# Decayed memory read, then a gated MLP plus product-key experts

A Trainium2 kernel in Tile, and a series of changes to it. Each change is traced through the code, then its result is given.

Each batch of T rows is held as four 128-row tiles: `attend`, `attend1` and `attend2` normalise them, apply a decayed memory on the tensor engine and leave the residual `y` in the `x` slots and the normalised `h` in its own. `select` and `choose` pick experts per token, `fetch` gathers 8 direct and 3 chunk table rows per tile with indirect DMAs from `nc.gpsimd`, `mlp` and `down` form the gated MLP in the PSUM tile `acc`, and `experts` adds the expert sums into `y` and stores it. `sequence(b)` interleaves these calls so that a tile is fetched one step before the previous tile's `experts`, and the next batch's memory stage runs beside them. Tile derives the order from data dependencies, from the slot counts of each tag and from the one bank of `look`, which `fetch` and `experts` share. A run-time flag starts `left_over` for expert entries beyond the capacity `CAP`.

## The inputs

The reference program's inputs, by name, type and shape:

~~~text
L0_attn_out: float32 [8, 512, 256]
L0_attn_W_write: float32 [256, 256]
L0_attn_W_read: float32 [256, 256]
L0_attn_decay: float32 []
L0_attn_log_alpha: float32 []
L0_ffn_Wq: float32 [512, 256]
L0_ffn_keys: float32 [4, 128, 2, 64]
L0_ffn_down_embed: float32 [4096, 256]
L0_ffn_up_embed: float32 [4096, 256]
L0_ffn_Wg: float32 [1024, 256]
L0_ffn_Wu: float32 [1024, 256]
L0_ffn_Wd: float32 [256, 1024]
~~~

## The kernel

This version passes the check below.

~~~python
from contextlib import ExitStack
import concourse.bass as bass
import concourse.tile as tile
from concourse import mybir
from concourse.masks import make_identity
from concourse._compat import with_exitstack
F32 = mybir.dt.float32
F32R = mybir.dt.float32r
F16 = mybir.dt.float16
BF16 = mybir.dt.bfloat16
U32 = mybir.dt.uint32
U16 = mybir.dt.uint16
AF = mybir.ActivationFunctionType
ALU = mybir.AluOpType
AX = mybir.AxisListType
PSUM = bass.MemoryType.PSUM
P = 128
EPS = 1e-5
TOPK = 8
NDIR = 8
NCH = 3
NSET = 8
NROW = 17
NDVE = 7
LAST_NDVE = (7, 6, 5, 3)
LOW = -3.0e38
STARTS = (0, 8, 16, 24, 26, 27, 28, 29)
NPAIR = 30
RANK, EXP, PROB, FIRST, NMETA = 0, 32, 64, 96, 97
@with_exitstack
def memory_then_peer_ffn(
    ctx: ExitStack,
    tc: tile.TileContext,
    x_in: bass.AP,
    w_write: bass.AP,
    w_readT: bass.AP,
    rates: bass.AP,
    w_q: bass.AP,
    keysT: bass.AP,
    table: bass.AP,
    w_gT: bass.AP,
    w_uT: bass.AP,
    w_dT: bass.AP,
    out: bass.AP,
):
    nc = tc.nc
    B, T, D = x_in.shape
    G, N, KEYS = keysT.shape
    H = G // 2
    E = table.shape[0]
    INTER = w_gT.shape[1]
    NT = T // P
    NC = D // P
    NI = INTER // P
    HK = H * TOPK
    TH = NT * H
    GH = H * KEYS
    CAP = NCH * P
    XLIM = E // KEYS
    const = ctx.enter_context(tc.tile_pool(name="const", bufs=1))
    one = ctx.enter_context(tc.tile_pool(name="one", bufs=1))
    two = ctx.enter_context(tc.tile_pool(name="two", bufs=2))
    three = ctx.enter_context(tc.tile_pool(name="three", bufs=3))
    rows = ctx.enter_context(tc.tile_pool(name="rows", bufs=NROW))
    ps_t = ctx.enter_context(tc.tile_pool(name="ps_t", bufs=1, space=PSUM))
    ps_s = ctx.enter_context(tc.tile_pool(name="ps_s", bufs=1, space=PSUM))
    ps_m = ctx.enter_context(tc.tile_pool(name="ps_m", bufs=2, space=PSUM))
    ps_a = ctx.enter_context(tc.tile_pool(name="ps_a", bufs=2, space=PSUM))
    ps_e = ctx.enter_context(tc.tile_pool(name="ps_e", bufs=1, space=PSUM))
    dram = ctx.enter_context(tc.tile_pool(name="dram", bufs=1, space=bass.MemoryType.DRAM))
    def ctile(name, shape, dt=F32):
        return const.tile(shape, dt, tag=name, name=name)
    xs = {}
    def load_x(b):
        xs[b] = []
        for i in range(NT):
            t = two.tile([P, D], F32, tag="x", name=f"x_{b}_{i}", bufs=10)
            nc.sync.dma_start(out=t, in_=x_in[b, i * P : (i + 1) * P, :])
            xs[b].append(t)
    rate = ctile("rate", [P, 2])
    nc.scalar.dma_start(out=rate, in_=rates[0].partition_broadcast(P))
    alpha = ctile("alpha", [P, 1])
    load_x(0)
    mhalf = ctile("mhalf", [P, NT])
    nc.gpsimd.memset(mhalf, -0.5)
    ident = ctile("ident", [P, P])
    make_identity(nc, ident)
    ident_b = ctile("ident_b", [P, P], BF16)
    nc.vector.tensor_copy(ident_b, ident)
    minus = ctile("minus", [P, P], F32R)
    nc.vector.tensor_scalar(minus, ident, -1.0, None, ALU.mult)
    lg = ctile("lg", [P, 1])
    nc.scalar.activation(lg, rate[:, 0:1], AF.Sigmoid)
    ln = nc.scalar.activation(lg, lg, AF.Ln)
    mask = ctile("mask", [P, T])
    with tc.issue_after(ln.ins):
        nc.scalar.activation(alpha, rate[:, 1:2], AF.Exp)
    kq = [ctile(f"kq{s}", [P, NC, G * KEYS], F32R) for s in "hl"]
    wc = [ctile(f"wc{s}", [P, NC, D], F32R) for s in "hl"]
    wg = [ctile(f"wg{s}", [P, NC, INTER], F32R) for s in "hl"]
    wu = [ctile(f"wu{s}", [P, NC, INTER], F32R) for s in "hl"]
    wd = ctile("wd", [P, NI, D])
    last = ctile("last", [P, 2 * D])
    def split(dst, at, src, eng=nc.vector):
        hi, lo = dst[0][at], dst[1][at]
        first = nc.scalar.copy(hi, src)
        return first, eng.tensor_tensor(lo, src, hi.bitcast(F32), ALU.subtract)
    def behind(instructions):
        stack = ExitStack()
        for ins in instructions:
            stack.enter_context(tc.issue_after(ins.ins))
        return stack
    def staged(name, parts, outer, inner, pool, tag):
        t = pool.tile([P, outer * inner], F32, tag=tag, name=name)
        return t[:parts].rearrange("p (a b) -> p a b", b=inner)
    ww_sb = staged("ww_sb", P, NC, D, rows, "row")
    wr_sb = staged("wr_sb", P, NC, D, rows, "row")
    ky_sb = staged("ky_sb", N, G, KEYS, one, "hot")
    prep = one.tile([P, NI, T], F32, tag="gT", name="prep").rearrange("p a b -> p (a b)")
    wg_sb, wu_sb = (
        prep[:, k * NC * INTER : (k + 1) * NC * INTER].rearrange("p (a b) -> p a b", b=INTER)
        for k in range(2)
    )
    wq_sb = wd[:N].rearrange("p a b -> p (a b)")[:, : G * D].rearrange("p (a b) -> p a b", b=D)
    nc.sync.dma_start(out=ww_sb, in_=w_write.rearrange("(c p) d -> p c d", p=P))
    nc.sync.dma_start(out=wr_sb, in_=w_readT.rearrange("(c p) d -> p c d", p=P))
    nc.sync.dma_start(out=wq_sb, in_=w_q.rearrange("(g n) d -> n g d", n=N))
    nc.sync.dma_start(out=ky_sb, in_=keysT.rearrange("g n k -> n g k"))
    nc.sync.dma_start(out=wg_sb, in_=w_gT.rearrange("(c p) f -> p c f", p=P))
    nc.sync.dma_start(out=wu_sb, in_=w_uT.rearrange("(c p) f -> p c f", p=P))
    nc.sync.dma_start(out=last, in_=table[E - 1].partition_broadcast(P))
    def prepare_memory():
        for c in range(NC):
            pool, tag = ((ps_s, "s"), (ps_e, "hp"))[c % 2]
            ps = pool.tile([P, 512], F32, tag=tag, name=f"wc_ps_{c}")
            for m in range(NC):
                nc.tensor.matmul(
                    ps[:, :D], lhsT=ww_sb[:, m, c * P : (c + 1) * P], rhs=wr_sb[:, m, :],
                    start=(m == 0), stop=(m == NC - 1),
                )
            wa = two.tile([P, D], F32, tag="sim", name=f"wa_{c}")
            nc.vector.tensor_scalar(wa, ps[:, :D], alpha, None, ALU.mult)
            split(wc, (slice(None), c, slice(None)), wa)
    def prepare_keys():
        for c in range(NC):
            for s in range(2):
                ps = ps_m.tile([P, 512], F32, tag="m", name=f"kq_ps_{c}_{s}")
                for h in range(H):
                    g = s * H + h
                    nc.tensor.matmul(
                        ps[:, h * KEYS : (h + 1) * KEYS],
                        lhsT=wq_sb[:, g, c * P : (c + 1) * P], rhs=ky_sb[:, g, :],
                        start=True, stop=True,
                    )
                split(kq, (slice(None), c, slice(s * GH, (s + 1) * GH)), ps[:, :GH])
        nc.sync.dma_start(out=wd, in_=w_dT.rearrange("(c p) d -> p c d", p=P))
    def prepare_mlp():
        for k in range(0, INTER, 512):
            for c in range(NC):
                sl = (slice(None), c, slice(k, k + 512))
                for dst, src in ((wg, wg_sb), (wu, wu_sb)):
                    nc.scalar.copy(dst[0][sl], src[sl])
                    nc.gpsimd.tensor_tensor(
                        dst[1][sl], src[sl], dst[0][sl].bitcast(F32), ALU.subtract)
    starts = ctile("starts", [P, TOPK, TH], U16)
    iota_i = ctile("iota_i", [P, TOPK, TH], U16)
    iota_e = ctile("iota_e", [P, HK, NT], U16)
    again = ctile("again", [P, NT, HK], F16)
    before = ctile("before", [P, P])
    place = ctile("place", [P, CAP], F16)
    turn = ctile("turn", [P, NCH])
    halfs = ctile("halfs", [P, B * NT])
    mids = ctile("mids", [P, B * NT])
    pair = ctile("pair", [P, TH, 32])
    at_xy = [ctile(f"at{k}", [P, 1 + 2 * TOPK, TH], U16) for k in range(2)]
    metas = [ctile(f"meta{k}", [P, NT, NMETA]) for k in range(2)]
    def small_constants():
        nc.gpsimd.iota(
            mask, pattern=[[1, T]], base=-1, channel_multiplier=-1,
            allow_small_or_imprecise_dtypes=True,
        )
        nc.vector.tensor_scalar_max(mask, mask, 0.0)
        nc.scalar.activation(mask, mask, AF.Exp, scale=lg)
        nc.gpsimd.affine_select(
            out=mask, in_=mask, pattern=[[1, T]], base=-1, channel_multiplier=-1,
            compare_op=ALU.is_ge, fill=0.0,
        )
        for i, st in enumerate(STARTS):
            nc.gpsimd.memset(starts[:, i, :], st)
        nc.gpsimd.iota(iota_i, pattern=[[1, TOPK], [0, TH]], base=0, channel_multiplier=0)
        nc.gpsimd.iota(iota_e, pattern=[[1, HK], [0, NT]], base=0, channel_multiplier=0)
        nc.gpsimd.memset(again, 1.0)
        nc.gpsimd.memset(again[:, :, 0:1], 0.0)
        nc.gpsimd.memset(before, 1.0)
        nc.gpsimd.affine_select(
            out=before, in_=before, pattern=[[1, P]], base=-1, channel_multiplier=-1,
            compare_op=ALU.is_ge, fill=0.0,
        )
        nc.gpsimd.iota(
            place, pattern=[[1, CAP]], base=0, channel_multiplier=0,
            allow_small_or_imprecise_dtypes=True,
        )
        nc.gpsimd.iota(
            turn, pattern=[[P, NCH]], base=1, channel_multiplier=1,
            allow_small_or_imprecise_dtypes=True,
        )
        nc.gpsimd.memset(pair, LOW)
        for t in at_xy:
            nc.gpsimd.memset(t[:, 0:1, :], 0)
    meta_dram = dram.tile([B * NT, P, NMETA], F32, tag="meta_dram", name="meta_dram")
    h_dram = dram.tile([B * NT, P, D], F32, tag="h_dram", name="h_dram")
    look = ps_e.tile([P, 512], F32, tag="look", name="look")
    look_m = look[:, : NCH * NMETA].rearrange("p (c n) -> p c n", c=NCH)
    look_t = look[:, NCH * NMETA + 1 :].bitcast(BF16)[:, :CAP]
    def mm3(ps, pairs_, start=True, stop=True):
        n = len(pairs_)
        for k, (a, b) in enumerate(pairs_):
            for q, (u, w) in enumerate(((0, 0), (0, 1), (1, 0))):
                nc.tensor.matmul(
                    ps, lhsT=a[u], rhs=b[w],
                    start=start and k == 0 and q == 0, stop=stop and k == n - 1 and q == 2,
                )
    def part(t, *at):
        return tuple(x[at] for x in t)
    ALL = slice(None)
    def norm_tile(src, name):
        stats = two.tile([P, 6], F32, tag="stats", name=f"stats_{name}", bufs=4)
        mv = two.tile([P, 2], F32, tag="mv", name=f"mv_{name}", bufs=4)
        rstd = two.tile([P, 1], F32, tag="rstdt", name=f"rstd_{name}", bufs=4)
        bias = two.tile([P, 1], F32, tag="biast", name=f"bias_{name}", bufs=4)
        nc.vector.bn_stats(stats, src)
        nc.vector.bn_aggr(mv, stats)
        nc.vector.tensor_scalar(rstd, mv[:, 1:2], EPS, None, ALU.add)
        nc.vector.tensor_scalar(bias, mv[:, 0:1], -1.0, None, ALU.mult)
        nc.gpsimd.tensor_tensor(rstd, rstd, mhalf[:, 0:1], ALU.pow)
        done = nc.gpsimd.tensor_tensor(bias, bias, rstd, ALU.mult)
        return rstd, bias, done
    def norm(src, name, total=None, by_pool=False):
        var = two.tile([P, NT], F32, tag="var", name=f"var_{name}")
        bias = two.tile([P, NT], F32, tag="bias", name=f"bias_{name}")
        rstd = two.tile([P, NT], F32, tag="rstd", name=f"rstd_{name}")
        neg = two.tile([P, NT], F32, tag="neg", name=f"neg_{name}")
        root = D ** -0.5
        if total is None:
            for i in range(NT):
                junk = one.tile([P, D], BF16, tag="junka", name=f"junkm_{name}_{i}")
                nc.scalar.activation(
                    junk, src[i], AF.Copy, scale=-root / D, accum_out=neg[:, i : i + 1])
        else:
            nc.vector.tensor_scalar(neg, total, -root / D, None, ALU.mult)
        for i in range(NT):
            junk = one.tile([P, D], BF16, tag="junka", name=f"junkv_{name}_{i}")
            nc.scalar.activation(
                junk, src[i], AF.Square, scale=root, bias=neg[:, i : i + 1],
                accum_out=var[:, i : i + 1])
        nc.vector.tensor_scalar(var, var, EPS, None, ALU.add)
        if by_pool:
            nc.gpsimd.tensor_tensor(rstd, var, mhalf, ALU.pow)
        else:
            tmp = two.tile([P, NT], F32, tag="tmp", name=f"tmp_{name}")
            nc.vector.tensor_scalar(
                rstd.bitcast(U32), var.bitcast(U32), 1, None, ALU.logical_shift_right)
            nc.vector.tensor_scalar(
                rstd.bitcast(U32), rstd.bitcast(U32), -1.0, float(0x5F3759DF), ALU.mult, ALU.add)
            nc.vector.tensor_scalar(var, var, -0.5, None, ALU.mult)
            for _ in range(3):
                nc.vector.tensor_tensor(tmp, rstd, rstd, ALU.mult)
                nc.vector.tensor_tensor(tmp, tmp, var, ALU.mult)
                nc.vector.scalar_tensor_tensor(rstd, tmp, 1.5, rstd, ALU.add, ALU.mult)
        nc.vector.scalar_tensor_tensor(bias, neg, 1.0 / root, rstd, ALU.mult, ALU.mult)
        return rstd, bias
    def chain(b, k, name):
        if name.startswith("tr_o") and b:
            turns = ((ps_t, "t"),)
        elif b:
            turns = ((ps_t, "t"), (ps_s, "s"), (ps_m, "m"), (ps_m, "m"))
        else:
            turns = ((ps_t, "t"), (ps_a, "a"), (ps_a, "a"))
        pool, tag = turns[k % len(turns)]
        return pool.tile([P, 512], F32, tag=tag, name=name)
    def transposed(src, dst, at, name):
        for c in range(NC):
            ps = chain(int(name[1:]), c, f"tr_{name}_{c}")
            at_c = (ALL, c, slice(at, at + T))
            def turn_tile(i):
                return nc.tensor.matmul(
                    ps[:, i * P : (i + 1) * P], lhsT=src[i][:, c * P : (c + 1) * P], rhs=ident,
                    is_transpose=True, start=(i == 0), stop=(i == NT - 1))
            with behind([turn_tile(0)]):
                for i in range(1, NT):
                    turn_tile(i)
            nc.scalar.copy(dst[0][at_c], ps)
            nc.tensor.matmul(
                ps, lhsT=minus, rhs=dst[0][at_c], start=False, stop=True, skip_group_check=True)
            nc.scalar.copy(dst[1][at_c], ps)
    def transposed_tile(src, dst, at, ps, name):
        t = ps[:, : NC * P]
        for c in range(NC):
            nc.tensor.transpose(t[:, c * P : (c + 1) * P], src[:, c * P : (c + 1) * P], ident)
        return split(dst, (ALL, ALL, slice(at, at + P)), t.rearrange("p (c t) -> p c t", c=NC))
    state = {}
    def attend_first():
        x = xs.pop(0)
        o = one.tile([P, NT, D], F32, tag="o", name="o_0")
        oT = [one.tile([P, NC, T + 2], F32R, tag=f"oT{s}", name=f"oT{s}_0") for s in "hl"]
        for t in oT:
            nc.vector.memset(t[:, :, 0:2].bitcast(F32), 0.0)
        sums = []
        for i in range(NT):
            rstd, bias, normed = norm_tile(x[i], f"a0_{i}")
            nc.scalar.activation(o[:, i, :], x[i], AF.Identity, scale=rstd, bias=bias)
            ps = chain(0, i, f"tr_o0_{i}")
            done = transposed_tile(o[:, i, :], oT, 2 + i * P, ps, f"o0_{i}")
        state[0] = dict(y=x, oT=oT)
        with behind([normed]):
            small_constants()
            for i in range(NT):
                nc.gpsimd.tensor_tensor(x[i], x[i], o[:, i, :], ALU.add)
        return done
    def attend2_first():
        y, v, sT = (state[0][k] for k in ("y", "v", "sT"))
        h = [two.tile([P, D], F32, tag="h", name=f"h_0_{i}", bufs=7) for i in range(NT)]
        hT = [one.tile([P, NC, T], F32R, tag=f"hT{s}", name=f"hT{s}_0") for s in "hl"]
        state[0] = dict(y=y, h=h, hT=hT)
        state[0]["best"] = one.tile([P, 2, TH, TOPK], F32, tag="best", name="best_0")
        def read(i):
            ps = chain(0, i, f"r_ps_0_{i}")
            for j in range(i + 1):
                nc.tensor.matmul(
                    ps[:, :D], lhsT=sT[j][:, (i - j) * P : (i - j + 1) * P], rhs=v[:, j, :],
                    start=(j == 0), stop=(j == i),
                )
            nc.vector.tensor_tensor(y[i], ps[:, :D], y[i], ALU.add)
            rstd, bias, _ = norm_tile(y[i], f"f0_{i}")
            nc.scalar.activation(h[i], y[i], AF.Identity, scale=rstd, bias=bias)
            nc.sync.dma_start(out=h_dram[i], in_=h[i])
        def turn_over(i):
            ps = ps_m.tile([P, 512], F32, tag="m", name=f"tr_h0_{i}")
            return transposed_tile(h[i], hT, i * P, ps, f"h0_{i}")
        for i in range(NT):
            read(i)
        turn_over(0)
        select(0, 0)
        turn_over(1)
        select(0, 1)
        turn_over(2)
        return turn_over(3)
    def attend(b):
        x = xs.pop(b)
        o = one.tile([P, NT, D], F32, tag="o", name=f"o_{b}")
        rstd, bias = norm(x, f"a{b}", by_pool=b > 0)
        rstd1 = two.tile([P, NT], F32, tag="rstd1", name=f"rstd1_{b}")
        nc.vector.tensor_scalar(rstd1, rstd, 1.0, None, ALU.add)
        for i in range(NT):
            nc.scalar.activation(
                o[:, i, :], x[i], AF.Identity, scale=rstd[:, i : i + 1], bias=bias[:, i : i + 1]
            )
        oT = [one.tile([P, NC, T + 2], F32R, tag=f"oT{s}", name=f"oT{s}_{b}") for s in "hl"]
        for t in oT:
            nc.vector.memset(t[:, :, 0:2].bitcast(F32), 0.0)
        transposed([o[:, i, :] for i in range(NT)], oT, 2, f"o{b}")
        for i in range(NT):
            nc.scalar.activation(
                x[i], x[i], AF.Identity, scale=rstd1[:, i : i + 1], bias=bias[:, i : i + 1]
            )
        state[b] = dict(y=x, oT=oT)
    def attend1(b):
        oT = state[b]["oT"]
        sT = []
        for j in range(NT):
            n = T - j * P
            w = max(n, 2 * P)
            ps = chain(b, j, f"s_ps_{b}_{j}")
            mm3(ps[:, :w], [
                (part(oT, ALL, c, slice(1 + j * P, 1 + (j + 1) * P)),
                 part(oT, ALL, c, slice(2 + T - w, 2 + T)))
                for c in range(NC)
            ])
            s = one.tile([P, n], F32, tag=f"s{j}", name=f"s_{b}_{j}")
            nc.vector.tensor_tensor(s, ps[:, w - n : w], mask[:, :n], ALU.mult)
            sT.append(s)
        v = one.tile([P, NT, D], F32, tag="o", name=f"v_{b}")
        for i in range(NT):
            ps = chain(b, i, f"v_ps_{b}_{i}")
            mm3(ps[:, :D], [
                (part(oT, ALL, c, slice(2 + i * P, 2 + (i + 1) * P)), part(wc, ALL, c, ALL))
                for c in range(NC)
            ])
            nc.scalar.copy(v[:, i, :], ps[:, :D])
        state[b].update(v=v, sT=sT)
    def attend2(b):
        y, v, sT = (state[b][k] for k in ("y", "v", "sT"))
        total = two.tile([P, NT], F32, tag="total", name=f"total_{b}")
        for i in range(NT):
            ps = chain(b, i, f"r_ps_{b}_{i}")
            for j in range(i + 1):
                nc.tensor.matmul(
                    ps[:, :D], lhsT=sT[j][:, (i - j) * P : (i - j + 1) * P], rhs=v[:, j, :],
                    start=(j == 0), stop=(j == i),
                )
            nc.vector.scalar_tensor_tensor(
                y[i], ps[:, :D], 1.0, y[i], ALU.mult, ALU.add,
                accum_out=total[:, i : i + 1])
        h = [two.tile([P, D], F32, tag="h", name=f"h_{b}_{i}", bufs=7) for i in range(NT)]
        rstd, bias = norm(y, f"f{b}", total)
        for i in range(NT):
            nc.scalar.activation(
                h[i], y[i], AF.Identity, scale=rstd[:, i : i + 1], bias=bias[:, i : i + 1]
            )
        for i in range(NT):
            nc.sync.dma_start(out=h_dram[b * NT + i], in_=h[i])
        hT = [one.tile([P, NC, T], F32R, tag=f"hT{s}", name=f"hT{s}_{b}") for s in "hl"]
        transposed(h, hT, 0, f"h{b}")
        state[b] = dict(y=y, h=h, hT=hT)
        state[b]["best"] = one.tile([P, 2, TH, TOPK], F32, tag="best", name=f"best_{b}")
    def select(b, i):
        hT, best, ats = state[b]["hT"], state[b]["best"], at_xy[b % 2]
        for s in range(2):
            ps = ps_s.tile([P, 512], F32, tag="s", name=f"sim_ps_{b}_{i}_{s}")
            mm3(ps[:, :GH], [
                (part(hT, ALL, c, slice(i * P, (i + 1) * P)),
                 part(kq, ALL, c, slice(s * GH, (s + 1) * GH)))
                for c in range(NC)
            ])
            sim = two.tile([P, H, KEYS + TOPK], F32, tag="sim", name=f"sim_{b}_{i}_{s}")
            nc.scalar.copy(sim[:, :, 0:KEYS], ps[:, :GH].rearrange("p (h k) -> p h k", h=H))
            for hd in range(H):
                q = i * H + hd
                keys = sim[:, hd, 0:KEYS]
                if s == 0:
                    top, where = sim[:, hd, KEYS:], sim[:, hd, KEYS - XLIM :]
                else:
                    top, where = best[:, s, q, :], keys
                nc.vector.max(out=top, in_=keys)
                nc.vector.max_index(
                    out=ats[:, 1 + s * TOPK : 1 + (s + 1) * TOPK, q], in_max=top, in_values=where)
            if s == 0:
                nc.scalar.copy(best[:, s, i * H : (i + 1) * H, :], sim[:, :, KEYS:])
    def choose(b, lo, hi):
        st = state[b]
        n = f"{b}_{lo}"
        best, ats = st["best"], at_xy[b % 2]
        nt, nq = hi - lo, (hi - lo) * H
        qs, ts = slice(lo * H, hi * H), slice(lo, hi)
        meta = metas[b % 2]
        if lo == 0:
            st.update(
                meta=meta,
                pd=two.tile([P, NT, NDIR + 1], F32, tag="pd", name=f"pd_{b}"),
                di=two.tile([P, NDIR, NT], U32, tag="di", name=f"di_{b}"),
                half=halfs[:, b * NT : (b + 1) * NT],
                mid=mids[:, b * NT : (b + 1) * NT],
            )
        meta = meta[:, ts]
        bx, by = best[:, 0, qs], best[:, 1, qs]
        prs = pair[:, qs]
        def bc(ap, *shape):
            return ap.to_broadcast([P, *shape])
        nc.vector.tensor_tensor(
            prs[:, :, 0:8], bc(bx[:, :, 0:1], nq, 8), by[:, :, 0:8], ALU.add)
        nc.vector.tensor_tensor(
            prs[:, :, 8:12], bc(bx[:, :, 1:2], nq, 4), by[:, :, 0:4], ALU.add)
        nc.vector.tensor_tensor(
            prs[:, :, 16:32].rearrange("p q (i j) -> p q i j", i=2)[:, :, :, 0:2],
            bc(bx[:, :, 2:4].unsqueeze(3), nq, 2, 2), bc(by[:, :, 0:2].unsqueeze(2), nq, 2, 2), ALU.add)
        nc.vector.tensor_tensor(
            prs[:, :, 26:30], bx[:, :, 4:8], bc(by[:, :, 0:1], nq, 4), ALU.add)
        sc = one.tile([P, nq, TOPK], F32, tag="sc", name=f"sc_{n}")
        pk = two.tile([P, TOPK, nq], U16, tag="pk", name=f"pk_{n}")
        for q in range(nq):
            nc.vector.max(out=sc[:, q, :], in_=prs[:, q, 0:NPAIR])
            nc.vector.max_index(out=pk[:, :, q], in_max=sc[:, q, :], in_values=prs[:, q, 0:NPAIR])
        pa = one.tile([P, nq, TOPK], F32, tag="pa", name=f"pa_{n}")
        nc.vector.tensor_tensor(pa, sc, bc(sc[:, :, 0:1], nq, TOPK), ALU.subtract)
        nc.scalar.activation(pa, pa, AF.Exp)
        tot = two.tile([P, nq], F32, tag="tot", name=f"tot_{n}")
        nc.vector.tensor_reduce(tot, pa, AX.X, ALU.add)
        nc.vector.reciprocal(tot, tot)
        nc.vector.tensor_tensor(pa, pa, bc(tot.unsqueeze(2), nq, TOPK), ALU.mult)
        paf = pa.rearrange("p q k -> p (q k)").rearrange("p (t e) -> p t e", t=nt)
        jj = two.tile([P, TOPK, nq], U16, tag="jj", name=f"jj_{n}")
        nc.vector.tensor_scalar(jj, pk, 7, None, ALU.bitwise_and)
        nc.vector.scalar_tensor_tensor(jj, pk, float(STARTS[4]), jj, ALU.is_lt, ALU.mult)
        step = two.tile([P, TOPK, nq], F16, tag="step", name=f"step_{n}")
        nc.vector.tensor_tensor(step, ats[:, 1 : 1 + TOPK, qs], ats[:, 0:TOPK, qs], ALU.subtract)
        hot = one.tile([P, 2, TOPK, TOPK, nq], F16, tag="hot", name=f"hot_{n}")
        shape = (TOPK, TOPK, nq)
        nc.vector.tensor_tensor(
            hot[:, 0], bc(pk.unsqueeze(2), *shape), bc(starts[:, :, 0:nq].unsqueeze(1), *shape), ALU.is_ge)
        nc.vector.tensor_tensor(
            hot[:, 1], bc(jj.unsqueeze(2), *shape), bc(iota_i[:, :, 0:nq].unsqueeze(1), *shape), ALU.is_equal)
        nc.vector.tensor_tensor(hot[:, 0], hot[:, 0], bc(step.unsqueeze(1), *shape), ALU.mult)
        nc.vector.tensor_tensor(
            hot[:, 1], hot[:, 1], bc(ats[:, 1 + TOPK :, qs].unsqueeze(1), *shape), ALU.mult)
        hv = hot.rearrange("p s k i q -> p (s k) i q")
        nc.vector.tensor_tensor(hv[:, :, 0:4, :], hv[:, :, 0:4, :], hv[:, :, 4:8, :], ALU.add)
        nc.vector.tensor_tensor(hv[:, :, 0:2, :], hv[:, :, 0:2, :], hv[:, :, 2:4, :], ALU.add)
        xy = one.tile([P, 2, nq, TOPK], F32, tag="xy", name=f"xy_{n}")
        nc.vector.tensor_tensor(
            xy.rearrange("p s q k -> p s k q"), hot[:, :, :, 0, :], hot[:, :, :, 1, :], ALU.add)
        xyf = xy.rearrange("p s q k -> p s (q k)").rearrange("p s (t e) -> p s t e", t=nt)
        ex = meta[:, :, EXP : EXP + HK]
        nc.vector.scalar_tensor_tensor(ex, xyf[:, 0], float(KEYS), xyf[:, 1], ALU.mult, ALU.add)
        ex16 = one.tile([P, HK, nt], U16, tag="ex16", name=f"ex16_{n}")
        nc.vector.scalar_tensor_tensor(
            ex16.rearrange("p e t -> p t e"), xyf[:, 0], float(XLIM), ex, ALU.is_lt, ALU.mult)
        pin = meta[:, :, PROB : PROB + HK]
        nc.vector.scalar_tensor_tensor(pin, xyf[:, 0], float(XLIM), paf, ALU.is_lt, ALU.mult)
        nc.vector.tensor_tensor(paf, paf, pin, ALU.subtract)
        pd = st["pd"][:, ts]
        nc.vector.tensor_reduce(pd[:, :, 0], paf, AX.X, ALU.add)
        pe = two.tile([P, NDIR, nt], U16, tag="pe", name=f"pe_{n}")
        rest = one.tile([P, nt, HK], F32, tag="rest", name=f"rest_{n}")
        for i in range(nt):
            nc.vector.max(out=pd[:, i, 1:], in_=pin[:, i, :])
            nc.vector.max_index(out=pe[:, :, i], in_max=pd[:, i, 1:], in_values=pin[:, i, :])
            nc.vector.match_replace(
                out=rest[:, i, :], in_to_replace=pd[:, i, 1:], in_values=pin[:, i, :], imm_value=0.0)
        who = one.tile([P, NDIR, HK, nt], U16, tag="hot", name=f"who_{n}")
        shape = (NDIR, HK, nt)
        nc.vector.tensor_tensor(
            who, bc(pe.unsqueeze(2), *shape), bc(iota_e[:, :, 0:nt].unsqueeze(1), *shape), ALU.is_equal)
        nc.vector.tensor_tensor(who, who, bc(ex16.unsqueeze(1), *shape), ALU.mult)
        m = HK // 2
        while m > 1:
            nc.vector.tensor_tensor(who[:, :, 0:m], who[:, :, 0:m], who[:, :, m : 2 * m], ALU.add)
            m //= 2
        di = st["di"][:, :, ts]
        nc.vector.tensor_tensor(di, who[:, :, 0], who[:, :, 1], ALU.add)
        lt = rest
        nc.vector.tensor_scalar(lt, rest, 0.0, None, ALU.is_gt)
        cnt = one.tile([P, nt, HK], F32, tag="cnt", name=f"cnt_{n}")
        nc.vector.tensor_tensor_scan(
            cnt.rearrange("p t e -> p (t e)"), again[:, 0:nt].rearrange("p t e -> p (t e)"),
            lt.rearrange("p t e -> p (t e)"), 0.0, ALU.mult, ALU.add)
        nc.vector.tensor_tensor(meta[:, :, RANK : RANK + HK], cnt, lt, ALU.mult)
        many = cnt[:, :, HK - 1]
        ps = ps_t.tile([P, 512], F32, tag="t", name=f"first_ps_{n}")
        nc.tensor.matmul(ps[:, :nt], lhsT=before, rhs=many, start=True, stop=True)
        first = meta[:, :, FIRST]
        nc.scalar.copy(first, ps[:, :nt])
        half, mid = st["half"][:, ts], st["mid"][:, ts]
        nc.vector.tensor_scalar(half, many, -0.5, 0.5, ALU.mult, ALU.add)
        nc.vector.scalar_tensor_tensor(mid, first, -1.0, half, ALU.mult, ALU.add)
        nc.sync.dma_start(
            out=meta_dram[b * NT + lo : b * NT + hi].rearrange("t p n -> p t n"), in_=meta)
    def mlp(b, fs):
        st = state[b]
        hT = st["hT"]
        if "gT" not in st:
            st["gT"] = one.tile([P, NI, T], F32, tag="gT", name=f"gT_{b}")
        gT = st["gT"]
        for f in fs:
            gu = []
            for w, which in ((wg, "g"), (wu, "u")):
                ps = ps_m.tile([P, 512], F32, tag="m", name=f"{which}_ps_{b}_{f}")
                mm3(ps, [
                    (part(w, ALL, c, slice(f * P, (f + 1) * P)), part(hT, ALL, c, ALL))
                    for c in range(NC)
                ])
                gu.append(ps)
            nc.scalar.activation(gT[:, f, :], gu[0], AF.Silu)
            nc.vector.tensor_tensor(gT[:, f, :], gT[:, f, :], gu[1], ALU.mult)
    def row(idx, name):
        t = rows.tile([P, 2 * D], F32, tag="row", name=name)
        nc.gpsimd.indirect_dma_start(
            out=t, out_offset=None, in_=table,
            in_offset=bass.IndirectOffsetOnAxis(ap=idx, axis=0),
        )
        return t
    def fetch(b, i):
        st = state[b]
        n = f"{b}_{i}"
        hs = [three.tile([P, D], F32R, tag=f"hs{s}", name=f"hs{s}_{n}") for s in "hl"]
        split(hs, (ALL, ALL), st["h"][i], nc.gpsimd)
        du = [row(st["di"][:, r, i : i + 1], f"du_{n}_{r}") for r in range(NDIR)]
        off = one.tile([P, CAP], F16, tag="off", name=f"off_{n}")
        nc.scalar.activation(off, place, AF.Abs, bias=st["mid"][:, i : i + 1])
        nc.scalar.activation(off, off, AF.Relu, bias=st["half"][:, i : i + 1])
        own = two.tile([P, CAP], F32R, tag="own", name=f"own_{n}")
        nc.scalar.activation(own, off, AF.Relu, scale=-1.0, bias=1.0)
        for c in range(NCH):
            nc.tensor.matmul(
                look_m[:, c, :], lhsT=own[:, c * P : (c + 1) * P].bitcast(F32),
                rhs=st["meta"][:, i, :], start=True, stop=True)
        own_b = one.tile([P, CAP], BF16, tag="own_b", name=f"own_b_{n}")
        nc.scalar.activation(own_b, off, AF.Relu, scale=-1.0, bias=1.0)
        rk = two.tile([P, NCH], F32, tag="rk", name=f"rk_{n}")
        nc.vector.tensor_tensor(rk, turn, look_m[:, :, FIRST], ALU.subtract)
        its = one.tile([P, NCH, HK], F32, tag="its", name=f"its_{n}")
        nc.vector.tensor_tensor(
            its, look_m[:, :, RANK : RANK + HK], rk.unsqueeze(2).to_broadcast([P, NCH, HK]),
            ALU.is_equal)
        both = one.tile([P, NCH, 2, HK], F32, tag="both", name=f"both_{n}")
        nc.vector.tensor_tensor(
            both, look_m[:, :, EXP : EXP + 2 * HK].rearrange("p c (q e) -> p c q e", q=2),
            its.unsqueeze(2).to_broadcast([P, NCH, 2, HK]), ALU.mult)
        ep = two.tile([P, NCH, 2], F32, tag="ep", name=f"ep_{n}")
        nc.vector.tensor_reduce(ep, both, AX.X, ALU.add)
        ci = two.tile([P, NCH], U32, tag="ci", name=f"ci_{n}")
        nc.scalar.copy(ci, ep[:, :, 0])
        cu = [row(ci[:, c : c + 1], f"cu_{n}_{c}") for c in range(NCH)]
        st.setdefault(i, {}).update(du=du, cu=cu, own=own, own_b=own_b, ep=ep, hs=hs)
    def down(b, i):
        st = state[b]
        acc = ps_a.tile([P, D], F32, tag="a", name=f"acc_{b}_{i}")
        for f in range(NI):
            nc.tensor.matmul(
                acc, lhsT=st["gT"][:, f, i * P : (i + 1) * P], rhs=wd[:, f, :],
                start=(f == 0), stop=False)
        st.setdefault(i, {})["acc"] = acc
    def experts(b, i):
        st = state[b]
        my = st[i]
        y, h, pd = st["y"], st["h"], st["pd"]
        du, cu, own, own_b, ep, hs = (my[k] for k in ("du", "cu", "own", "own_b", "ep", "hs"))
        n = f"{b}_{i}"
        if "acc" not in my:
            down(b, i)
        acc = my["acc"]
        yi = y[i]
        w = two.tile([P, NDIR + 1], F32, tag="w", name=f"w_{n}")
        co = two.tile([P, NDIR + 1], F32, tag="co", name=f"co_{n}")
        wp = two.tile([P, NCH], F32, tag="wp", name=f"wp_{n}")
        def dot(r):
            junk = one.tile([P, D], BF16, tag="junkb", name=f"junk_{n}_{r}", bufs=2)
            dn = du[r - 1][:, 0:D] if r else last[:, 0:D]
            nc.vector.scalar_tensor_tensor(
                junk, dn, 1.0, h[i], ALU.mult, ALU.mult, accum_out=w[:, r : r + 1])
        def dot_chunk(c):
            hp = ps_e.tile([P, D], F32, tag="hp", name=f"hp_{n}_{c}")
            for q in range(2):
                nc.tensor.matmul(
                    hp, lhsT=own[:, c * P : (c + 1) * P], rhs=hs[q],
                    start=(q == 0), stop=(q == 1))
            junk = one.tile([P, D], BF16, tag="junkb", name=f"junkc_{n}_{c}", bufs=2)
            nc.vector.scalar_tensor_tensor(
                junk, cu[c][:, 0:D], 1.0, hp, ALU.mult, ALU.mult, accum_out=wp[:, c : c + 1])
        def weigh(lo, hi):
            nc.scalar.activation(co[:, lo:hi], w[:, lo:hi], AF.Silu)
            nc.vector.tensor_tensor(co[:, lo:hi], co[:, lo:hi], pd[:, i, lo:hi], ALU.mult)
        def add(r):
            up = du[r - 1][:, D : 2 * D] if r else last[:, D : 2 * D]
            nc.vector.scalar_tensor_tensor(yi, up, co[:, r : r + 1], yi, ALU.mult, ALU.add)
        def add_by_tensor(r):
            diag = three.tile([P, P], F32, tag="diag", name=f"diag_{n}_{r}")
            nc.scalar.activation(diag, ident, AF.Copy, scale=co[:, r : r + 1])
            nc.tensor.matmul(acc, lhsT=diag, rhs=du[r - 1][:, D : 2 * D], start=False, stop=False)
        ndve = NDVE if b + 1 < B else LAST_NDVE[i]
        first_half, second_half = range(0, NDIR // 2 + 1), range(NDIR // 2 + 1, NDIR + 1)
        by_tensor = range(1, 1 + NDIR - ndve)
        adds = [r for r in range(NDIR + 1) if r not in by_tensor]
        for r in first_half:
            dot(r)
        weigh(0, NDIR // 2 + 1)
        for r in by_tensor:
            if r in first_half:
                add_by_tensor(r)
        for r in second_half:
            dot(r)
            if adds[0] in first_half:
                add(adds.pop(0))
        weigh(NDIR // 2 + 1, NDIR + 1)
        for r in by_tensor:
            if r in second_half:
                add_by_tensor(r)
        for c in range(NCH):
            dot_chunk(c)
            if adds:
                add(adds.pop(0))
        for r in adds:
            add(r)
        cp = two.tile([P, NCH], F32, tag="cp", name=f"cp_{n}")
        nc.scalar.activation(cp, wp, AF.Silu)
        nc.vector.tensor_tensor(cp, cp, ep[:, :, 1], ALU.mult)
        tp = look_t
        for c in range(NCH):
            nc.tensor.transpose(tp[:, c * P : (c + 1) * P], own_b[:, c * P : (c + 1) * P], ident_b)
        for c in range(NCH):
            ot = three.tile([P, P], F32, tag="ot", name=f"ot_{n}_{c}")
            nc.scalar.activation(ot, tp[:, c * P : (c + 1) * P], AF.Copy, scale=cp[:, c : c + 1])
            nc.tensor.matmul(acc, lhsT=ot, rhs=cu[c][:, D : 2 * D], start=False, stop=(c == NCH - 1))
        nc.vector.tensor_tensor(yi, yi, acc, ALU.add)
        nc.sync.dma_start(out=out[b, i * P : (i + 1) * P, :], in_=yi)
    def left_over(at, meta_dram, h_dram, out_t):
        mt = one.tile([P, NMETA], F32, tag="f_meta", name="f_meta")
        hh = two.tile([P, D], F32, tag="h", name="f_h", bufs=7)
        yy = two.tile([P, D], F32, tag="h", name="f_y", bufs=7)
        nc.sync.dma_start(out=mt, in_=meta_dram[at])
        nc.sync.dma_start(out=hh, in_=h_dram[at])
        nc.sync.dma_start(out=yy, in_=out_t[at])
        room = one.tile([P, 1], F32, tag="f_room", name="f_room")
        nc.vector.tensor_scalar(room, mt[:, FIRST : FIRST + 1], -1.0, float(CAP), ALU.mult, ALU.add)
        nc.vector.tensor_scalar_max(room, room, 0.0)
        left = one.tile([P, HK], F32, tag="f_left", name="f_left")
        nc.vector.scalar_tensor_tensor(
            left, mt[:, RANK : RANK + HK], room, mt[:, PROB : PROB + HK], ALU.is_gt, ALU.mult)
        fi = one.tile([P, HK], U32, tag="f_idx", name="f_idx")
        nc.vector.tensor_scalar_min(fi, mt[:, EXP : EXP + HK], float(E - 1))
        for g in range(0, HK, NSET):
            w = two.tile([P, NSET], F32, tag="f_w", name=f"f_w_{g}")
            d = [row(fi[:, g + r : g + r + 1], f"f_du_{g}_{r}") for r in range(NSET)]
            for r in range(NSET):
                junk = one.tile([P, D], BF16, tag="junkb", name=f"f_junk_{g}_{r}", bufs=2)
                nc.vector.scalar_tensor_tensor(
                    junk, d[r][:, 0:D], 1.0, hh, ALU.mult, ALU.mult, accum_out=w[:, r : r + 1])
            nc.scalar.activation(w, w, AF.Silu)
            nc.vector.tensor_tensor(w, w, left[:, g : g + NSET], ALU.mult)
            for r in range(NSET):
                nc.vector.scalar_tensor_tensor(
                    yy, d[r][:, D : 2 * D], w[:, r : r + 1], yy, ALU.mult, ALU.add)
        nc.sync.dma_start(out=out_t[at], in_=yy)
    with behind(attend_first()):
        prepare_memory()
        attend1(0)
        prepare_keys()
        prepare_mlp()
        started = attend2_first()
    def sequence(b):
        more = b + 1 < B
        if b:
            down(b - 1, 2)
            down(b - 1, 3)
            select(b, 0)
            select(b, 1)
            fetch(b - 1, 3)
            experts(b - 1, 2)
        select(b, 2)
        select(b, 3)
        mlp(b, range(0, 2))
        mlp(b, range(2, 4))
        if more:
            load_x(b + 1)
            attend(b + 1)
        mlp(b, range(4, 6))
        choose(b, 0, NT)
        fetch(b, 0)
        mlp(b, range(6, NI))
        if b:
            experts(b - 1, 3)
            del state[b - 1]
        if more:
            attend1(b + 1)
        fetch(b, 1)
        experts(b, 0)
        fetch(b, 2)
        experts(b, 1)
        if more:
            attend2(b + 1)
    with behind(started):
        sequence(0)
    for b in range(1, B):
        sequence(b)
    fetch(B - 1, 3)
    experts(B - 1, 2)
    experts(B - 1, 3)
    nc.vector.tensor_tensor(mids, mids, halfs, ALU.add)
    nc.vector.tensor_scalar(mids, mids, -1.0, 1.0, ALU.mult, ALU.add)
    top = one.tile([P, 1], F32, tag="top", name="top")
    nc.vector.tensor_reduce(top, mids, AX.X, ALU.max)
    tps = ps_t.tile([P, T], F32, tag="t", name="top_ps")
    nc.tensor.transpose(tps[:1, :P], top, ident)
    over = one.tile([1, 1], F32, tag="over", name="over")
    nc.vector.tensor_reduce(over, tps[:1, :P], AX.X, ALU.max)
    overi = one.tile([1, 1], mybir.dt.int32, tag="overi", name="overi")
    nc.vector.tensor_scalar(overi, over, float(CAP), None, ALU.is_gt)
    out_t = out.rearrange("b (i p) d -> (b i) p d", p=P)
    flag = nc.values_load(overi[0:1, 0:1], min_val=0, max_val=1)
    with tc.If(flag > 0):
        with tc.For_i(0, B * NT, 1) as at:
            left_over(at, meta_dram, h_dram, out_t)
def kernel(**inputs):
    import numpy as _np
    import concourse.bacc as _bacc
    import concourse.tile as _tile
    from concourse import mybir as _mybir
    from concourse.bass_utils import run_bass_kernel_spmd as _run
    a = {k: _np.asarray(v) for k, v in inputs.items()}
    keys = a["L0_ffn_keys"]
    heads, n_keys, sides, dim = keys.shape
    keysT = keys.transpose(2, 0, 3, 1)
    n_in = a["L0_ffn_down_embed"].shape[0] // n_keys
    keysT = _np.stack([_np.concatenate([keysT[0, :, :, n_in:], keysT[0, :, :, :n_in]], axis=-1), keysT[1]])
    laid = {
        "x": a["L0_attn_out"],
        "w_write": a["L0_attn_W_write"],
        "w_readT": a["L0_attn_W_read"].T,
        "rates": _np.stack([a["L0_attn_decay"], a["L0_attn_log_alpha"]]).reshape(1, 2),
        "w_q": a["L0_ffn_Wq"],
        "keysT": keysT.reshape(sides * heads, dim, n_keys),
        "table": _np.concatenate([a["L0_ffn_down_embed"], a["L0_ffn_up_embed"]], axis=1),
        "w_gT": a["L0_ffn_Wg"].T,
        "w_uT": a["L0_ffn_Wu"].T,
        "w_dT": a["L0_ffn_Wd"].T,
    }
    nc = _bacc.Bacc("TRN2", target_bir_lowering=False, num_devices=1)
    arrays, args = {}, []
    for name, v in laid.items():
        v = _np.ascontiguousarray(v)
        arrays[f"in_{name}_dram"] = v
        args.append(nc.dram_tensor(f"in_{name}_dram", v.shape, _mybir.dt.from_np(v.dtype), kind="ExternalInput").ap())
    args.append(nc.dram_tensor("out_0_dram", laid["x"].shape, _mybir.dt.float32, kind="ExternalOutput").ap())
    with _tile.TileContext(nc) as tc:
        memory_then_peer_ffn(tc, *args)
    r = _run(nc, [arrays], core_ids=[0])
    return r.results[0]["out_0_dram"]
~~~

## The check

Each version is built for the chip and then run in the instruction-level simulator with its race detector on. The run must end, and the outputs must be finite and agree with the reference within bounds. A version can fail by a data race (a PSUM bank conflict among them), a semaphore race, a deadlock, NaN or inf, wrong values, a read of memory that it has not written, or a refusal by the build. The simulator fills memory that was never written with NaN and refuses most reads of bytes that still belong to an earlier tile. Tile gives a tile its slot at its first write; tiles of one tag take their slots in the order in which the code first writes them, while other ready work may be reordered; a deadlock over slots is found when the kernel is built.

## Change 1, to the kernel above

~~~diff
--- before.py
+++ after.py
@@ -20,7 +20,7 @@
 NDIR = 8
 NCH = 3
 NSET = 8
-NROW = 17
+NROW = 18
 NDVE = 7
 LAST_NDVE = (7, 6, 5, 3)
 LOW = -3.0e38
@@ -319,7 +319,7 @@
         return done
     def attend2_first():
         y, v, sT = (state[0][k] for k in ("y", "v", "sT"))
-        h = [two.tile([P, D], F32, tag="h", name=f"h_0_{i}", bufs=7) for i in range(NT)]
+        h = [two.tile([P, D], F32, tag="h", name=f"h_0_{i}", bufs=8) for i in range(NT)]
         hT = [one.tile([P, NC, T], F32R, tag=f"hT{s}", name=f"hT{s}_0") for s in "hl"]
         state[0] = dict(y=y, h=h, hT=hT)
         state[0]["best"] = one.tile([P, 2, TH, TOPK], F32, tag="best", name="best_0")
@@ -401,7 +401,7 @@
             nc.vector.scalar_tensor_tensor(
                 y[i], ps[:, :D], 1.0, y[i], ALU.mult, ALU.add,
                 accum_out=total[:, i : i + 1])
-        h = [two.tile([P, D], F32, tag="h", name=f"h_{b}_{i}", bufs=7) for i in range(NT)]
+        h = [two.tile([P, D], F32, tag="h", name=f"h_{b}_{i}", bufs=8) for i in range(NT)]
         rstd, bias = norm(y, f"f{b}", total)
         for i in range(NT):
             nc.scalar.activation(
@@ -684,8 +684,8 @@
         nc.sync.dma_start(out=out[b, i * P : (i + 1) * P, :], in_=yi)
     def left_over(at, meta_dram, h_dram, out_t):
         mt = one.tile([P, NMETA], F32, tag="f_meta", name="f_meta")
-        hh = two.tile([P, D], F32, tag="h", name="f_h", bufs=7)
-        yy = two.tile([P, D], F32, tag="h", name="f_y", bufs=7)
+        hh = two.tile([P, D], F32, tag="h", name="f_h", bufs=8)
+        yy = two.tile([P, D], F32, tag="h", name="f_y", bufs=8)
         nc.sync.dma_start(out=mt, in_=meta_dram[at])
         nc.sync.dma_start(out=hh, in_=h_dram[at])
         nc.sync.dma_start(out=yy, in_=out_t[at])
@@ -719,38 +719,42 @@
     def sequence(b):
         more = b + 1 < B
         if b:
+            down(b - 1, 1)
             down(b - 1, 2)
-            down(b - 1, 3)
             select(b, 0)
             select(b, 1)
-            fetch(b - 1, 3)
-            experts(b - 1, 2)
+            fetch(b - 1, 2)
+            experts(b - 1, 1)
+            down(b - 1, 3)
         select(b, 2)
         select(b, 3)
-        mlp(b, range(0, 2))
-        mlp(b, range(2, 4))
         if more:
             load_x(b + 1)
             attend(b + 1)
-        mlp(b, range(4, 6))
+        if b:
+            fetch(b - 1, 3)
+            experts(b - 1, 2)
+        mlp(b, range(0, 2))
+        mlp(b, range(2, 4))
         choose(b, 0, NT)
         fetch(b, 0)
+        if more:
+            attend1(b + 1)
+        mlp(b, range(4, 6))
         mlp(b, range(6, NI))
         if b:
             experts(b - 1, 3)
             del state[b - 1]
-        if more:
-            attend1(b + 1)
         fetch(b, 1)
-        experts(b, 0)
-        fetch(b, 2)
-        experts(b, 1)
         if more:
             attend2(b + 1)
+        experts(b, 0)
     with behind(started):
         sequence(0)
     for b in range(1, B):
         sequence(b)
+    fetch(B - 1, 2)
+    experts(B - 1, 1)
     fetch(B - 1, 3)
     experts(B - 1, 2)
     experts(B - 1, 3)
~~~

The change raises `NROW` to 18 and every `"h"` request to 8 `bufs`, and moves expert, MLP and attention calls in `sequence`, some of the expert calls into the next iteration. Two things are to be checked: whether every tile waiting for an `x`, `h`, `row` or `acc` slot has it freed by work that does not depend on the waiter, and whether the enlarged `rows` and `two` pools fit in SBUF.

At `load_x(b + 1)` the live `x` tiles are four of batch b and tiles 2 and 3 of batch b - 1, since `experts(b - 1, 1)` stands earlier: 6 + 4 = 10. At `attend2(b + 1)`, `experts(b - 1, 3)` is past and four `h` tiles of batch b are live: 4 + 4 = 8. `down(b - 1, 3)` follows `experts(b - 1, 1)`, so two `acc` tiles are live at most.

`row` and the single `own_b` slot fall short in code order. A `fetch` writes 11 rows while the previous fetch holds 11, so with 18 slots 7 start and 4 wait. The next `experts` call frees the held 11 and the held `own_b`. It needs nothing of the new fetch except its turn on `look`, and those `look_m` accesses need `own` and `off`, no row. `off` frees once the previous `own_b` is written, after an `experts` call coded earlier. No circle forms.

The added slots cost 2048 + 1024 bytes at `D` = 256. With KEYS = 128 and INTER = 1024 all pools reach about 207,200 bytes, and the Trainium skill's SBUF page gives about 208 KiB usable.

Verdict: it passes the check.

Result: the version passed the check.

## Change 2, on top of change 1

~~~diff
--- before.py
+++ after.py
@@ -20,7 +20,7 @@
 NDIR = 8
 NCH = 3
 NSET = 8
-NROW = 18
+NROW = 16
 NDVE = 7
 LAST_NDVE = (7, 6, 5, 3)
 LOW = -3.0e38
~~~

The change lowers `NROW` from 18 to 16, so the `rows` pool holds two fewer gathered table tiles. Two things are to be checked: whether the gathers of `fetch(b, 0)` get slots freed by `experts(b - 1, 3)` without that call depending on them, and whether no `nc.gpsimd` work queued behind a waiting gather is needed by the `experts` call that frees its slot.

`fetch(b, 0)` issues 8 `du` and 3 `cu` gathers. `experts(b - 1, 2)` is coded earlier, so only the 11 rows of `fetch(b - 1, 3)` are held: 5 of 16 slots serve the new gathers and 6 wait for `experts(b - 1, 3)`. That call reads rows, `own`, `own_b`, `hs` and `ep` of its own fetch. All it waits for in `fetch(b, 0)` is the bank of `look`, where its transposes follow the `look_m` matmuls and reads. Those need `own` and `off`; the one `off` slot frees when tile 3's `own_b` is written, which waits for the slot that `experts(b - 1, 2)`, coded earlier, frees. No row is involved, so the 11 slots come free.

`experts` contains no `nc.gpsimd` line; its `hs` was split before its own fetch's gathers. Between `fetch(b, 0)` and `experts(b - 1, 3)` stand `attend1` and `mlp`, which use tensor, vector and scalar. Between `fetch(b, 1)` and `experts(b, 0)` stands `attend2`, whose `norm` keeps `by_pool=False`. The other two fetches are followed directly by their `experts`. Nothing needed queues behind a waiting gather.

Verdict: it passes the check.

Result: the version passed the check.

## Change 3, on top of change 1

~~~diff
--- before.py
+++ after.py
@@ -20,7 +20,7 @@
 NDIR = 8
 NCH = 3
 NSET = 8
-NROW = 18
+NROW = 17
 NDVE = 7
 LAST_NDVE = (7, 6, 5, 3)
 LOW = -3.0e38
~~~

The change lowers `NROW` from 18 to 17, with the reordered `sequence` and the 8 `"h"` slots kept. Two things are to be checked: whether 17 `row` slots cover `fetch(b, 0)` while the rows of `fetch(b - 1, 3)` await `experts(b - 1, 3)`, and whether the initial `ww_sb` and `wr_sb` tiles of tag `"row"` are released before the gathers need their slots.

When `fetch(b, 0)` is reached, `experts(b - 1, 2)` is past and the 11 rows of `fetch(b - 1, 3)` are held. Of 17 slots 6 remain, so 6 gathers start and 5 wait. `experts(b - 1, 3)` frees the 11. It reads rows, `own_b` and `ep` of its own fetch, and its transposes into `look_t` come after the new fetch's `look_m` accesses. These take `own` and `off`: `own` has two slots, and the single `off` slot frees once tile 3's `own_b` is written, which waits for the slot freed by the transposes of `experts(b - 1, 2)`, coded earlier. None of this waits for a row, so the five gathers get their slots.

`ww_sb` and `wr_sb` take two `row` slots, and their only readers are the matmuls of `prepare_memory`. Those matmuls make `wc`, all of which enters each `v` in `attend1(0)`. From `v` follow `y`, `h`, `hT`, `best` and at last the indices `di` that the first gathers use. Every gather therefore comes after the last read of both tiles, and all 17 slots serve the gathers.

Verdict: it passes the check.

Result: the version passed the check.

## Change 4, on top of change 3

~~~diff
--- before.py
+++ after.py
@@ -745,10 +745,14 @@
         if b:
             experts(b - 1, 3)
             del state[b - 1]
+        if more:
+            attend1(b + 1)
         fetch(b, 1)
+        experts(b, 0)
+        fetch(b, 2)
+        experts(b, 1)
         if more:
             attend2(b + 1)
-        experts(b, 0)
     with behind(started):
         sequence(0)
     for b in range(1, B):
~~~

The change inserts `attend1(b + 1)`, `fetch(b, 2)` and `experts(b, 1)` near the end of `sequence` and moves `experts(b, 0)` before `attend2(b + 1)`. Two things are to be checked: whether `experts` runs exactly once for every tile `(b, i)` across consecutive `sequence` calls and the tail, and whether each `attend1(b + 1)` call finds `oT` intact and leaves `v` and `sT` valid for `attend2(b + 1)`.

`sequence(b)` now calls `fetch(b, 2)` and `experts(b, 1)` before `attend2(b + 1)`, and `sequence(b + 1)` still calls both for the same tiles in its first `if b:` block. Tile 1 passes through `experts` twice, and the second pass reads the `own_b` that `fetch(b, 1)` stored, so that tile lives until then.

Take batch 0. The first `fetch(0, 2)` writes `off`, but its `own_b` needs the only `own_b` slot, held by tile 1 for the second `experts(0, 1)`. The first `off` therefore stays held, still to be read for `own_b`. The second `fetch(0, 2)` wants the only `off` slot and waits, so its `own` and `look_m` accesses wait. The second `experts(0, 1)` is coded after them; Tile orders its transposes into `look_t`, the same bank, behind them. Those transposes alone would free tile 1's `own_b`. The circle is closed.

The repeated `attend1(b + 1)` leaves `oT` unchanged and writes equal `v` and `sT` into new tiles, so that place holds. Adding tile 1's experts twice to `y` is a second fault, but the build stops first.

Verdict: it deadlocks.

Result: the version deadlocked.

~~~text
DeadlockException: Deadlock detected!
Tile oTh_3_3185 (needed by I-3187, InstMemset from kernel.py::360) is waiting for a slot of tag 'oTh' of pool 'one' (bufs=1); all of that tag's slots are held by oTh_2_1814.
Tile oTl_3_3186 (needed by I-3188, InstMemset from kernel.py::360) is waiting for a slot of tag 'oTl' of pool 'one' (bufs=1); all of that tag's slots are held by oTl_2_1815.
Tile off_0_2_1597 (needed by I-1598, InstActivation from kernel.py::578) is waiting for a slot of tag 'off' of pool 'one' (bufs=1); all of that tag's slots are held by off_0_2_1286.
Tile own_b_0_2_1294 (needed by I-1295, InstActivation from kernel.py::587) is waiting for a slot of tag 'own_b' of pool 'one' (bufs=1); all of that tag's slots are held by own_b_0_1_1149.
[cut]
~~~

## Change 5, to the kernel above

~~~diff
--- before.py
+++ after.py
@@ -732,9 +732,16 @@
         if more:
             load_x(b + 1)
             attend(b + 1)
-        mlp(b, range(4, 6))
+        if b:
+            fetch(b - 1, 3)
+            experts(b - 1, 2)
+        mlp(b, range(0, 2))
+        mlp(b, range(2, 4))
         choose(b, 0, NT)
         fetch(b, 0)
+        if more:
+            attend1(b + 1)
+        mlp(b, range(4, 6))
         mlp(b, range(6, NI))
         if b:
             experts(b - 1, 3)
~~~

The change inserts `fetch(b - 1, 3)`, `experts(b - 1, 2)`, `mlp` over 0 to 3 and `attend1(b + 1)` into `sequence`, and moves `mlp(b, range(4, 6))` after `fetch(b, 0)`. Two things are to be checked: whether each `y` tile receives its expert and `acc` sums exactly once, and whether `gT`, `v` and `sT` hold the right values when `down` and `attend2` read them.

`sequence(b)` now holds `fetch(b - 1, 3)` and `experts(b - 1, 2)` twice. The second `experts` finds the same `y` and `acc` and would add every term again, so the sums are not taken once. It also reads tile 2's old `own_b`, which therefore stays live.

The repeated `mlp` rewrites the same four blocks of `gT` from the same `hT` before `down` reads them, and the repeated `attend1` makes equal `v` and `sT` from an untouched `oT`. That place holds.

Slots decide before any value. With b = 1, the first `fetch(0, 3)` writes `off`, but its `own_b` waits for the one slot held by tile 2, so `off` stays held for that read. The second `fetch(0, 3)` waits for the one `off` slot, and with it `own` and the `look_m` accesses. The second `experts(0, 2)` must transpose tile 2's `own_b` into `look_t` after them: the Trainium skill's PSUM page wants accesses guarded by bank, and Tile orders them so. Only that transpose frees tile 2's `own_b`, so the circle closes.

Verdict: it deadlocks.

Result: the version deadlocked.

~~~text
DeadlockException: Deadlock detected!
Tile off_0_3_1994 (needed by I-1995, InstActivation from kernel.py::578) is waiting for a slot of tag 'off' of pool 'one' (bufs=1); all of that tag's slots are held by off_0_3_1661.
Tile own_b_0_3_1669 (needed by I-1670, InstActivation from kernel.py::587) is waiting for a slot of tag 'own_b' of pool 'one' (bufs=1); all of that tag's slots are held by own_b_0_2_1358.
Tile x_3_0_3322 (needed by I-3323, InstDMACopy from kernel.py::78) is waiting for a slot of tag 'x' of pool 'two' (bufs=10); all of that tag's slots are held by x_0_2_94, x_0_3_96, x_1_0_674, x_1_1_676, x_1_2_678, x_1_3_680, x_2_0_1896, x_2_1_1898, x_2_2_1900, x_2_3_1902.
[cut]
~~~
